# A change to a kernel

A Trainium2 kernel in Tile. Each change is traced through the code before it is run; then its result is given, and at the end why.

## The inputs

The reference program's inputs, by name, type and shape:

~~~text
x: float32 [32, 128, 128]
ctx_1024: float32 [32, 128, 128]
L0_attn_ddlerp_w: float32 [128, 128]
L0_attn_mix_r: float32 [128]
L0_attn_mix_k: float32 [128]
L0_attn_mix_v: float32 [128]
L0_attn_mix_g: float32 [128]
L0_attn_mix_w: float32 [128]
L0_attn_r_w: float32 [128, 128]
L0_attn_k_w: float32 [128, 128]
L0_attn_v_w: float32 [128, 128]
L0_attn_g_w: float32 [128, 128]
L0_attn_w_w: float32 [128, 128]
L0_attn_out_w: float32 [128, 128]
L0_attn_gn_weight: float32 [128]
L0_attn_gn_bias: float32 [128]
L0_xattn_wq_w: float32 [128, 1024]
L0_xattn_wq_b: float32 [1024]
L0_xattn_wk_w: float32 [128, 1024]
L0_xattn_wk_b: float32 [1024]
L0_xattn_wv_w: float32 [128, 1024]
L0_xattn_wv_b: float32 [1024]
L0_xattn_mk: float32 [1, 128, 1024]
L0_xattn_mv: float32 [1, 128, 1024]
L0_xattn_wo_w: float32 [1024, 128]
L0_xattn_wo_b: float32 [128]
L0_ffn_router_w: float32 [8, 128]
L0_ffn_w1: float32 [8, 512, 128]
L0_ffn_b1: float32 [8, 512]
L0_ffn_w2: float32 [8, 128, 512]
L0_ffn_b2: float32 [8, 128]
L1_attn_mask: int32 [2, 256]
L1_attn_Wq: float32 [128, 128]
L1_attn_Wk: float32 [128, 128]
L1_attn_Wv: float32 [128, 128]
L1_attn_gq: float32 [8]
L1_attn_bq: float32 [8]
L1_attn_gk: float32 [8]
L1_attn_bk: float32 [8]
L1_attn_Wo: float32 [128, 128]
L1_attn_bo: float32 [128]
L1_xattn_W_proj: float32 [128, 128]
L1_xattn_b_proj: float32 [128]
L1_ffn_weight: float32 [128, 128]
L1_ffn_bias: float32 [128]
L1_ffn_delta_w: float32 [128, 4]
L1_ffn_delta_act: float32 [1]
~~~

## The kernel

This version passes the check below.

~~~python
import math
from contextlib import ExitStack
import numpy as np
import concourse.bass as bass
import concourse.tile as tile
from concourse import mybir
from concourse._compat import with_exitstack
from concourse.masks import make_identity
F32 = mybir.dt.float32
BF16 = mybir.dt.bfloat16
I32 = mybir.dt.int32
AF = mybir.ActivationFunctionType
ALU = mybir.AluOpType
AX = mybir.AxisListType
PSUM = bass.MemoryType.PSUM
P = 128
NB, T, D = 32, 128, 128
GB = 4
NG = NB // GB
GT = GB * T
H, DH = 16, 8
XH, XD = 16, 64
E, FF = 8, 512
NF = FF // P
NEG = -1e30
LN_EPS = 1e-5
GN_EPS = 0.00064
WINDOW = 64
COLS = {}
for _name, _n in (("mix_r", 1), ("mix_k", 1), ("mix_v", 1), ("mix_g", 1), ("mix_w", 1),
                  ("gn_w", 1), ("gn_b", 1), ("bq", 8), ("bk", 8), ("b1", E * NF),
                  ("gq", 1), ("lbq", 1), ("gk", 1), ("lbk", 1)):
    _at = sum(n for _, n in COLS.values())
    COLS[_name] = (_at, _n)
NCOL = sum(n for _, n in COLS.values())
ROWS = {}
for _name, _n in (("bv", XH * XD), ("wo_b", D), ("bo", D), ("b_proj", D), ("f_b", D), ("d_act", 1)):
    _at = sum(n for _, n in ROWS.values())
    ROWS[_name] = (_at, _n)
NROW = sum(n for _, n in ROWS.values())
RW_DD, RW_K, RW_G, RW_W, RW_OUT, RW_R, RW_V = 0, 1, 2, 3, 4, 5, 5 + DH
NRW = 5 + 2 * DH
@with_exitstack
def decoder_kernel(ctx: ExitStack, tc: tile.TileContext, a: dict, out: bass.AP):
    nc = tc.nc
    vec, act, pool, pe, sync = nc.vector, nc.scalar, nc.gpsimd, nc.tensor, nc.sync
    const = ctx.enter_context(tc.tile_pool(name="const", bufs=1))
    small = ctx.enter_context(tc.tile_pool(name="small", bufs=3))
    work = ctx.enter_context(tc.tile_pool(name="work", bufs=2))
    ps_big = ctx.enter_context(tc.tile_pool(name="ps_big", bufs=2, space=PSUM))
    ps_sm = ctx.enter_context(tc.tile_pool(name="ps_sm", bufs=4, space=PSUM))
    def big(name):
        return ps_big.tile([P, 2, 512], F32, tag="big", name=name)
    def bank(shape, name):
        return ps_sm.tile(shape, F32, tag="sm", name=name)
    def load(name, shape, src):
        t = const.tile(shape, F32, tag=name, name=name)
        sync.dma_start(out=t, in_=src)
        return t
    x = []
    xv = a["x"].rearrange("b t d -> t b d")
    ov = out.rearrange("b t d -> t b d")
    for g in range(NG):
        xg = const.tile([P, GB, D], F32, tag=f"x{g}", name=f"x{g}")
        x.append(xg)
    def load_x(g):
        sync.dma_start(out=x[g], in_=xv[:, g * GB : (g + 1) * GB, :])
    load_x(0)
    layer0 = ExitStack()
    rw_pool = layer0.enter_context(tc.tile_pool(name="rw", bufs=2))
    rw = rw_pool.tile([P, NRW, D], F32, tag="rw", bufs=1, name="rw")
    sync.dma_start(out=rw, in_=a["rw"])
    cols = load("cols", [P, NCOL], a["cols"])
    for g in range(1, NG):
        load_x(g)
    rows = load("rows", [P, NROW], a["rows"].partition_broadcast(P))
    wq = load("wq", [P, XH * XD], a["wq"])
    wk = load("wk", [P, XH * XD], a["wk"])
    wv = load("wv", [P, XH * XD], a["wv"])
    mkT = load("mkT", [P, 8, T], a["mkT"].rearrange("(c p) m -> p c m", p=P))
    mvx = const.tile([P, XH, XD + 1], F32, tag="mvx", name="mvx")
    sync.dma_start(out=mvx[:, :, 0:XD], in_=a["mv"].rearrange("p (h d) -> p h d", d=XD))
    pool.memset(mvx[:, :, XD : XD + 1], 1.0)
    wo = load("wo", [P, 8, D], a["wo"].rearrange("(c p) n -> p c n", p=P))
    rwt = load("rwt", [P, E], a["routerT"])
    b2 = load("b2", [E, D], a["b2"])
    w1 = load("w1", [P, E * FF], a["w1T"])
    w2 = load("w2", [P, NF, E * D], a["w2T"].rearrange("(f p) n -> p f n", p=P))
    wqkv = load("wqkv", [P, 3 * D], a["wqkvT"])
    wproj = load("wproj", [P, 2, D], a["woT"].rearrange("(c p) n -> p c n", p=P))
    fw = load("fw", [P, D], a["fw"])
    fdw = load("fdw", [P, 4], a["fdw"])
    def col(name, i=0):
        at, n = COLS[name]
        assert i < n
        return cols[:, at + i : at + i + 1]
    def row(name):
        at, n = ROWS[name]
        return rows[:, at : at + n]
    ident = const.tile([P, P], F32, tag="ident", name="ident")
    make_identity(nc, ident)
    ident16 = const.tile([P, P], BF16, tag="ident16", name="ident16")
    vec.tensor_copy(ident16, ident)
    hm = const.tile([P, H], F32, tag="hm", name="hm")
    pool.memset(hm, 1.0)
    pool.affine_select(out=hm, in_=hm, pattern=[[-DH, H]], compare_op=ALU.is_ge, fill=0.0,
                       base=0, channel_multiplier=1)
    pool.affine_select(out=hm, in_=hm, pattern=[[DH, H]], compare_op=ALU.is_ge, fill=0.0,
                       base=DH - 1, channel_multiplier=-1)
    gmean = const.tile([P, H], F32, tag="gmean", name="gmean")
    vec.tensor_scalar_mul(gmean, hm, 1.0 / DH)
    hms = const.tile([P, H], F32, tag="hms", name="hms")
    vec.tensor_scalar_mul(hms, hm, 1.0 / math.sqrt(DH))
    center = const.tile([P, H, DH], F32, tag="center", name="center")
    vec.scalar_tensor_tensor(out=center, in0=hm.unsqueeze(2).to_broadcast([P, H, DH]),
                             scalar=-1.0 / DH, in1=ident.rearrange("p (h d) -> p h d", d=DH),
                             op0=ALU.mult, op1=ALU.add)
    causal = const.tile([P, T], BF16, tag="causal", name="causal")
    pool.memset(causal, 0.0)
    pool.affine_select(out=causal, in_=causal, pattern=[[-1, T]], compare_op=ALU.is_ge, fill=NEG,
                       base=0, channel_multiplier=1)
    band = const.tile([P, T], BF16, tag="band", name="band")
    pool.memset(band, 0.0)
    pool.affine_select(out=band, in_=band, pattern=[[-1, T]], compare_op=ALU.is_ge, fill=NEG,
                       base=WINDOW, channel_multiplier=1)
    pool.affine_select(out=band, in_=band, pattern=[[1, T]], compare_op=ALU.is_ge, fill=NEG,
                       base=WINDOW, channel_multiplier=-1)
    mhalf = const.tile([P, P], F32, tag="mhalf", name="mhalf")
    pool.memset(mhalf, -0.5)
    rank = const.tile([P, 1, E], F32, tag="rank", name="rank")
    pool.iota(rank, pattern=[[-1, E]], base=E, channel_multiplier=0,
              allow_small_or_imprecise_dtypes=True)
    def bc(ap, n):
        return ap.unsqueeze(len(ap.shape)).to_broadcast([*ap.shape, n])
    def layernorm(g, tag):
        st = small.tile([P, GB, 6], F32, tag="ln_st", name=f"{tag}_st{g}")
        mvar = small.tile([P, GB, 2], F32, tag="ln_mv", name=f"{tag}_mv{g}")
        for i in range(GB):
            vec.bn_stats(st[:, i], x[g][:, i])
            vec.bn_aggr(mvar[:, i], st[:, i])
        ve = small.tile([P, GB], F32, tag="ln_ve", name=f"{tag}_ve{g}")
        vec.tensor_scalar_add(ve, mvar[:, :, 1], LN_EPS)
        rstd = small.tile([P, GB], F32, tag="ln_rstd", name=f"{tag}_rstd{g}")
        pool.tensor_tensor(rstd, ve, mhalf[:, 0:GB], ALU.pow)
        xn = work.tile([P, GB, D], F32, tag="xn", name=f"{tag}_xn{g}")
        for i in range(GB):
            vec.tensor_scalar(xn[:, i], x[g][:, i], mvar[:, i, 0:1], rstd[:, i : i + 1],
                              ALU.subtract, ALU.mult)
        return xn
    def transposed(src, name):
        ps = bank([P, GB, T], name)
        for i in range(GB):
            pe.transpose(ps[:, i], src[:, i], ident)
        return ps
    def layernorm_T(g, tag):
        ps = transposed(layernorm(g, tag), f"{tag}_xnp{g}")
        xnT = work.tile([P, GB, T], F32, tag="xnT", name=f"{tag}_xnT{g}")
        act.copy(xnT, ps)
        return xnT
    def residual(g, y_ps):
        vec.tensor_add(x[g], x[g], y_ps)
    def add_bias(g, name):
        pool.tensor_add(x[g], x[g], row(name).unsqueeze(1).to_broadcast([P, GB, D]))
    def rwkv(g, wp):
        xp = wp.tile([P, GB, T + 1], F32, tag="xp", name=f"xp{g}")
        pool.memset(xp[:, :, 0:1], 0.0)
        ps = transposed(layernorm(g, "rw"), f"rw_xnp{g}")
        act.copy(xp[:, :, 1 : T + 1], ps)
        xc, xs = xp[:, :, 1 : T + 1], xp[:, :, 0:T]
        def w(i):
            return rw[:, i, :]
        def flat(t):
            return t.rearrange("p b t -> p (b t)")
        dd_ps = bank([P, GB, T], f"dd_ps{g}")
        pe.matmul(dd_ps, w(RW_DD), xs, start=True, stop=True)
        dd = wp.tile([P, GB, T], F32, tag="dd", name=f"dd{g}")
        act.activation(dd, dd_ps, AF.Tanh)
        act.activation(dd, dd, AF.Sigmoid)
        dx = wp.tile([P, GB, T], F32, tag="dx", name=f"dx{g}")
        pool.tensor_sub(dx, xc, xs)
        la = wp.tile([P, GB, T], F32, tag="la", name=f"la{g}")
        lb = wp.tile([P, GB, T], F32, tag="lb", name=f"lb{g}")
        vec.tensor_mul(dd, dd, dx)
        pool.tensor_add(la, xs, dd)
        pool.tensor_sub(lb, dx, dd)
        def lerp(mix):
            t = wp.tile([P, GB, T], F32, tag="lerp", bufs=6, name=f"l_{mix}{g}")
            vec.scalar_tensor_tensor(out=t, in0=lb, scalar=col(mix), in1=la,
                                     op0=ALU.mult, op1=ALU.add)
            return t
        lk, lw = lerp("mix_k"), lerp("mix_w")
        k_ps = bank([P, GB, T], f"k_ps{g}")
        pe.matmul(k_ps, w(RW_K), lk, start=True, stop=True)
        k_sb = wp.tile([P, GB, T], F32, tag="k_sb", name=f"k_sb{g}")
        act.copy(k_sb, k_ps)
        w_ps = bank([P, GB, T], f"w_ps{g}")
        pe.matmul(w_ps, w(RW_W), lw, start=True, stop=True)
        dec = wp.tile([P, GB, T], F32, tag="dec", name=f"dec{g}")
        act.activation(dec, w_ps, AF.Sigmoid)
        pool.tensor_scalar(dec, dec, math.exp(-0.5), 1.0, ALU.mult, ALU.mult)
        pool.memset(dec[:, :, 0:1], 0.0)
        lr, lv, lg = lerp("mix_r"), lerp("mix_v"), lerp("mix_g")
        g_ps = bank([P, GB, T], f"g_ps{g}")
        pe.matmul(g_ps, w(RW_G), lg, start=True, stop=True)
        gate = wp.tile([P, GB, T], F32, tag="gate", name=f"gate{g}")
        act.activation(gate, g_ps, AF.Sigmoid)
        vec.tensor_mul(gate, gate, g_ps)
        cen_ps = bank([P, GB, T], f"cen_ps{g}")
        for j in range(DH):
            vr = big(f"vr{g}_{j}")
            pe.matmul(vr[:, 0], w(RW_V + j), lv, start=True, stop=True)
            pe.matmul(vr[:, 1], w(RW_R + j), lr, start=True, stop=True)
            u = wp.tile([P, GT], F32, tag="u", name=f"u{g}_{j}")
            vec.tensor_mul(u, flat(k_sb), vr[:, 0])
            s = wp.tile([P, GT], F32, tag="s", name=f"s{g}_{j}")
            vec.tensor_tensor_scan(s, flat(dec), u, 0.0, ALU.mult, ALU.add)
            o = wp.tile([P, GT], F32, tag="o", name=f"o{g}_{j}")
            vec.tensor_mul(o, s, vr[:, 1])
            pe.matmul(flat(cen_ps), center.rearrange("p h d -> p (h d)"), o,
                      start=(j == 0), stop=(j == DH - 1))
        cen = wp.tile([P, GB, T], F32, tag="cen", name=f"cen{g}")
        act.copy(cen, cen_ps)
        sq = wp.tile([P, GB, T], F32, tag="sq", name=f"sq{g}")
        act.activation(sq, cen_ps, AF.Square)
        var_ps = bank([P, GB, H], f"var_ps{g}")
        for b in range(GB):
            pe.matmul(var_ps[:, b], sq[:, b], gmean, start=True, stop=True)
        ve = small.tile([P, GB, H], F32, tag="gn_ve", name=f"gn_ve{g}")
        vec.tensor_scalar_add(ve, var_ps, GN_EPS)
        rstd = small.tile([P, GB, H], F32, tag="gn_rstd", name=f"gn_rstd{g}")
        pool.tensor_tensor(rstd, ve, mhalf[:, 0 : GB * H].rearrange("p (b h) -> p b h", b=GB), ALU.pow)
        rexp = wp.tile([P, GB, H, DH], F32, tag="rexp", name=f"rexp{g}")
        pool.tensor_copy(rexp, bc(rstd, DH))
        rs_ps = bank([P, GB, T], f"rs_ps{g}")
        for b in range(GB):
            pe.transpose(rs_ps[:, b], rexp[:, b].rearrange("p h d -> p (h d)"), ident)
        vec.tensor_mul(cen, cen, rs_ps)
        pool.tensor_scalar(cen, cen, col("gn_w"), col("gn_b"), ALU.mult, ALU.add)
        pool.tensor_mul(cen, cen, gate)
        y_ps = bank([P, GB, D], f"rw_y{g}")
        for b in range(GB):
            pe.matmul(y_ps[:, b], cen[:, b], w(RW_OUT), start=True, stop=True)
        residual(g, y_ps)
    def load_ctxT(g):
        t = work.tile([P, GB, T], F32, tag="ctxT", name=f"ctxT{g}")
        sync.dma_start(out=t, in_=a["ctxT"][:, g * GT : (g + 1) * GT].rearrange("p (b t) -> p b t", t=T))
        return t
    def xattn0(g, wp):
        cT = load_ctxT(g)
        xnT = layernorm_T(g, "xa")
        add_bias(g, "wo_b")
        qT, kT = [], []
        for c in range(8):
            q_ps = bank([P, GB, T], f"xq_ps{g}_{c}")
            pe.matmul(q_ps, wq[:, c * P : (c + 1) * P], xnT, start=True, stop=True)
            t = wp.tile([P, GB, T], F32, tag="xqT", bufs=12, name=f"xqT{g}_{c}")
            vec.tensor_scalar(t, q_ps, col("bq", c), 1.0 / math.sqrt(XD), ALU.add, ALU.mult)
            qT.append(t)
            k_ps = bank([P, GB, T], f"xk_ps{g}_{c}")
            pe.matmul(k_ps, wk[:, c * P : (c + 1) * P], cT, start=True, stop=True)
            t = wp.tile([P, GB, T], F32, tag="xkT", bufs=12, name=f"xkT{g}_{c}")
            act.activation(t, k_ps, AF.Identity, bias=col("bk", c))
            kT.append(t)
        y_ps = None
        for b in range(GB):
            n = f"{g}_{b}"
            vx = wp.tile([P, XH, XD + 1], F32, tag="vx", name=f"vx{n}")
            pool.memset(vx[:, :, XD : XD + 1], 1.0)
            v_ps = big(f"v_ps{n}")
            for j in range(2):
                pe.matmul(v_ps[:, j], cT[:, b], wv[:, j * 512 : (j + 1) * 512], start=True, stop=True)
            vec.tensor_add(vx[:, :, 0:XD], v_ps.rearrange("p j (h d) -> p (j h) d", d=XD),
                           row("bv").rearrange("p (h d) -> p h d", d=XD))
            o_sb = wp.tile([P, XH, XD], F32, tag="o_sb", name=f"xo{n}")
            for q4 in range(4):
                m = f"{n}_{q4}"
                sc = big(f"sc{m}")
                for pp in range(2):
                    for par in range(2):
                        r = slice(par * XD, (par + 1) * XD)
                        c = 2 * q4 + pp
                        at = pp * 2 * T
                        pe.matmul(sc[:, par, at : at + T], qT[c][r, b], kT[c][r, b],
                                  start=True, stop=True)
                        pe.matmul(sc[:, par, at + T : at + 2 * T], qT[c][r, b], mkT[r, c],
                                  start=True, stop=True)
                nm = small.tile([P, 2, 2], F32, tag="nm", name=f"nm{m}")
                vec.tensor_reduce(nm, sc.rearrange("p j (c k) -> p j c k", k=2 * T), AX.X, ALU.max,
                                  negate=True)
                e = wp.tile([P, 2, 2, 2, T], F32, tag="e", name=f"e{m}")
                for par in range(2):
                    for pp in range(2):
                        act.activation(e[:, pp, par], sc[:, par, pp * 2 * T : (pp + 1) * 2 * T]
                                       .rearrange("p (c k) -> p c k", k=T),
                                       AF.Exp, bias=nm[:, par, pp : pp + 1])
                eT = wp.tile([P, 4, 2, T], F32, tag="eT", name=f"eT{m}")
                for pp in range(2):
                    tr = bank([P, 2, 2, T], f"tr{m}_{pp}")
                    for par in range(2):
                        for c in range(2):
                            pe.transpose(tr[:, par, c], e[:, pp, par, c], ident)
                    (act.copy if pp else vec.tensor_copy)(eT[:, 2 * pp : 2 * pp + 2], tr)
                av = bank([P, 4, XD + 1], f"av{m}")
                for i in range(4):
                    pe.matmul(av[:, i], eT[:, i, 0], vx[:, 4 * q4 + i], start=True, stop=False)
                    pe.matmul(av[:, i], eT[:, i, 1], mvx[:, 4 * q4 + i], start=False, stop=True)
                rs = small.tile([P, 4], F32, tag="xrs", name=f"xrs{m}")
                vec.reciprocal(rs, av[:, :, XD])
                vec.tensor_mul(o_sb[:, 4 * q4 : 4 * q4 + 4], av[:, :, 0:XD], bc(rs, XD))
            oT = wp.tile([P, 8, T], F32, tag="oT", name=f"xoT{n}")
            of = o_sb.rearrange("p h d -> p (h d)")
            for half in range(2):
                tr = bank([P, 4, T], f"otr{n}_{half}")
                for i in range(4):
                    c = half * 4 + i
                    pe.transpose(tr[:, i], of[:, c * P : (c + 1) * P], ident)
                (act.copy if half else vec.tensor_copy)(oT[:, half * 4 : half * 4 + 4], tr)
            y_ps = bank([P, D], f"xy{n}")
            for c in range(8):
                pe.matmul(y_ps, oT[:, c], wo[:, c], start=(c == 0), stop=(c == 7))
            vec.tensor_add(x[g][:, b], x[g][:, b], y_ps)
    def moe(g, wp):
        xnT = layernorm_T(g, "moe")
        lg_ps = bank([P, GB, E], f"lg_ps{g}")
        for b in range(GB):
            pe.matmul(lg_ps[:, b], xnT[:, b], rwt, start=True, stop=True)
        def st(shape, tag):
            return small.tile(shape, F32, tag=tag, name=f"{tag}{g}")
        lg = st([P, GB, E], "lg")
        vec.tensor_copy(lg, lg_ps)
        def first_max(src, i):
            m = st([P, GB], f"m{i}")
            vec.tensor_reduce(m, src, AX.X, ALU.max)
            hot = st([P, GB, E], f"hot{i}")
            vec.tensor_tensor(hot, src, bc(m, E), ALU.is_equal)
            vec.tensor_mul(hot, hot, rank.to_broadcast([P, GB, E]))
            km = st([P, GB], f"km{i}")
            vec.tensor_reduce(km, hot, AX.X, ALU.max)
            vec.tensor_tensor(hot, hot, bc(km, E), ALU.is_equal)
            return m, hot
        m1, hot1 = first_max(lg, 1)
        rest = st([P, GB, E], "rest")
        vec.scalar_tensor_tensor(out=rest, in0=hot1, scalar=-3e38, in1=lg, op0=ALU.mult, op1=ALU.add)
        m2, hot2 = first_max(rest, 2)
        th = st([P, GB], "th")
        vec.tensor_sub(th, m1, m2)
        act.activation(th, th, AF.Tanh, scale=0.5)
        wa, wb = st([P, GB], "wa"), st([P, GB], "wb")
        vec.tensor_scalar(wa, th, 0.5, 0.5, ALU.mult, ALU.add)
        vec.tensor_scalar(wb, th, -0.5, 0.5, ALU.mult, ALU.add)
        wg = st([P, GB, E], "wg")
        vec.tensor_mul(hot1, hot1, bc(wa, E))
        vec.tensor_mul(hot2, hot2, bc(wb, E))
        vec.tensor_add(wg, hot1, hot2)
        wgT_ps = bank([E, GB, T], f"wgT_ps{g}")
        for b in range(GB):
            pe.transpose(wgT_ps[:, b], wg[:, b], ident)
        wgT = small.tile([E, GB, T], F32, tag="wgT", name=f"wgT{g}")
        act.copy(wgT, wgT_ps)
        b_ps = bank([P, GB, D], f"b2_ps{g}")
        for b in range(GB):
            pe.matmul(b_ps[:, b], wgT[:, b], b2, start=True, stop=True)
        residual(g, b_ps)
        for e in range(E):
            hT = wp.tile([P, NF, GB, T], F32, tag="hT", name=f"hT{g}_{e}")
            for f2 in range(NF // 2):
                h_ps = big(f"h_ps{g}_{e}_{f2}")
                for i in range(2):
                    f = 2 * f2 + i
                    pe.matmul(h_ps[:, i], w1[:, e * FF + f * P : e * FF + (f + 1) * P], xnT,
                              start=True, stop=True)
                    act.activation(hT[:, f].rearrange("p b t -> p (b t)"), h_ps[:, i], AF.Gelu,
                                   bias=col("b1", e * NF + f))
            y_ps = bank([P, GB, D], f"moe_y{g}_{e}")
            for b in range(GB):
                for f in range(NF):
                    pe.matmul(y_ps[:, b], hT[:, f, b], w2[:, f, e * D : (e + 1) * D],
                              start=(f == 0), stop=(f == NF - 1))
            for b in range(GB):
                vec.scalar_tensor_tensor(out=x[g][:, b], in0=y_ps[:, b], scalar=wg[:, b, e : e + 1],
                                         in1=x[g][:, b], op0=ALU.mult, op1=ALU.add)
    def attn16(g, tag, wp, qT, kT, headmask, vx, mask, w_out):
        o_sb = wp.tile([P, GB, H, DH], F32, tag="o16", name=f"{tag}_o{g}")
        for b in range(GB):
            n = f"{tag}{g}_{b}"
            km = wp.tile([P, H, T], F32, tag="km", name=f"km{n}")
            pool.tensor_mul(km, kT[:, b].unsqueeze(1).to_broadcast([P, H, T]), bc(headmask, T))
            eT = wp.tile([P, H, T], F32, tag="eT16", name=f"eT{n}")
            for half in range(2):
                m = f"{n}_{half}"
                sc = big(f"sc{m}")
                for j in range(2):
                    h0 = half * 8 + j * 4
                    scj = sc[:, j].rearrange("p (h k) -> p h k", k=T)
                    pe.matmul(scj, ident16, mask.unsqueeze(1).to_broadcast([P, 4, T]),
                              start=True, stop=False)
                    pe.matmul(scj, qT[:, b], km[:, h0 : h0 + 4], start=False, stop=True)
                scv = sc.rearrange("p j (h k) -> p (j h) k", k=T)
                nm = small.tile([P, 8], F32, tag="nm16", name=f"nm{m}")
                vec.tensor_reduce(nm, scv, AX.X, ALU.max, negate=True)
                e = wp.tile([P, 8, T], F32, tag="e16", name=f"e{m}")
                vec.tensor_add(e, scv, bc(nm, T))
                act.activation(e, e, AF.Exp)
                for j in range(2):
                    tr = bank([P, 4, T], f"tr{m}_{j}")
                    for i in range(4):
                        pe.transpose(tr[:, i], e[:, 4 * j + i], ident)
                    h0 = half * 8 + j * 4
                    act.copy(eT[:, h0 : h0 + 4], tr)
            av = bank([P, H, DH + 1], f"av{n}")
            for h in range(H):
                pe.matmul(av[:, h], eT[:, h], vx[:, b, h], start=True, stop=True)
            rs = small.tile([P, H], F32, tag="rs16", name=f"rs{n}")
            vec.reciprocal(rs, av[:, :, DH])
            vec.tensor_mul(o_sb[:, b], av[:, :, 0:DH], bc(rs, DH))
        ps = transposed(o_sb.rearrange("p b h d -> p b (h d)"), f"{tag}_otr{g}")
        oT = wp.tile([P, GB, T], F32, tag="oT16", name=f"{tag}_oT{g}")
        act.copy(oT, ps)
        y_ps = bank([P, GB, D], f"{tag}_y{g}")
        for b in range(GB):
            pe.matmul(y_ps[:, b], oT[:, b], w_out, start=True, stop=True)
        residual(g, y_ps)
    def attn1(g, wp):
        xnT = layernorm_T(g, "sa")
        add_bias(g, "bo")
        qk = wp.tile([P, GB, 2 * H, DH], F32, tag="qk", name=f"qk{g}")
        vx = wp.tile([P, GB, H, DH + 1], F32, tag="vx16", name=f"sa_vx{g}")
        pool.memset(vx[:, :, :, DH : DH + 1], 1.0)
        for b in range(GB):
            ps = bank([P, 3 * H, DH], f"qkv_ps{g}_{b}")
            pe.matmul(ps.rearrange("p h d -> p (h d)"), xnT[:, b], wqkv, start=True, stop=True)
            act.copy(qk[:, b], ps[:, 0 : 2 * H])
            vec.tensor_copy(vx[:, b, :, 0:DH], ps[:, 2 * H : 3 * H])
        ng = GB * 2 * H
        qkv = qk.rearrange("p b h d -> p (b h) d")
        mean = small.tile([P, ng], F32, tag="qk_mean", name=f"qk_mean{g}")
        vec.tensor_reduce(mean, qkv, AX.X, ALU.add)
        vec.tensor_scalar_mul(mean, mean, 1.0 / DH)
        vec.tensor_sub(qkv, qkv, bc(mean, DH))
        sq = wp.tile([P, ng, DH], F32, tag="qk_sq", name=f"qk_sq{g}")
        act.activation(sq, qkv, AF.Square)
        var = small.tile([P, ng], F32, tag="qk_var", name=f"qk_var{g}")
        vec.tensor_reduce(var, sq, AX.X, ALU.add)
        vec.tensor_scalar(var, var, 1.0 / DH, LN_EPS, ALU.mult, ALU.add)
        rstd = small.tile([P, ng], F32, tag="qk_rstd", name=f"qk_rstd{g}")
        pool.tensor_tensor(rstd, var, mhalf[:, 0:ng], ALU.pow)
        vec.tensor_mul(qkv, qkv, bc(rstd, DH))
        res = []
        for i, (gg, bb) in enumerate((("gq", "lbq"), ("gk", "lbk"))):
            ps = transposed(qk[:, :, i * H : (i + 1) * H].rearrange("p b h d -> p b (h d)"), f"qkT{i}_ps{g}")
            t = wp.tile([P, GB, T], F32, tag=f"qkT{i}", name=f"qkT{i}_{g}")
            vec.tensor_scalar(t, ps, col(gg), col(bb), ALU.mult, ALU.add)
            res.append(t)
        return lambda: attn16(g, "sa", wp, res[0], res[1], hm, vx, causal, wproj[:, 0])
    def xattn1(g, wp):
        cT = load_ctxT(g)
        cx = wp.tile([P, GB, D], F32, tag="cx", name=f"cx{g}")
        sync.dma_start(out=cx, in_=a["ctx"].rearrange("b t d -> t b d")[:, g * GB : (g + 1) * GB])
        vx = wp.tile([P, GB, H, DH + 1], F32, tag="vx16", name=f"wa_vx{g}")
        pool.memset(vx[:, :, :, DH : DH + 1], 1.0)
        for b in range(GB):
            pool.tensor_copy(vx[:, b, :, 0:DH], cx[:, b].rearrange("p (h d) -> p h d", d=DH))
        xnT = layernorm_T(g, "wa")
        add_bias(g, "b_proj")
        return lambda: attn16(g, "wa", wp, xnT, cT, hms, vx, band, wproj[:, 1])
    RND = 0.5 * 1.5 * 2.0**23
    def quantise(src, nblk, factor, wp, tag):
        amax = small.tile([P, nblk], F32, tag=f"{tag}_amax", name=f"{tag}_amax")
        vec.tensor_reduce(amax, src, AX.X, ALU.max, apply_absolute_value=True)
        vec.tensor_scalar_max(amax, amax, 1e-30)
        vec.tensor_single_scalar(amax.bitcast(I32), amax.bitcast(I32), 0x7F800000, ALU.bitwise_and)
        scale = small.tile([P, nblk], F32, tag=f"{tag}_scale", name=f"{tag}_scale")
        factor(scale, amax)
        inv = small.tile([P, nblk], F32, tag=f"{tag}_inv", name=f"{tag}_inv")
        vec.reciprocal(inv, scale)
        shape = [P, nblk, 32]
        t = wp.tile(shape, F32, tag=f"{tag}_t", name=f"{tag}_t")
        vec.tensor_mul(t, src, bc(inv, 32))
        vec.tensor_scalar(t, t, 6.0, -6.0, ALU.min, ALU.max)
        c = wp.tile(shape, F32, tag=f"{tag}_c", name=f"{tag}_c")
        vec.tensor_single_scalar(c.bitcast(I32), t.bitcast(I32), 0x7F800000, ALU.bitwise_and)
        vec.tensor_scalar(c, c, 1.0, 4.0, ALU.max, ALU.min)
        vec.scalar_tensor_tensor(out=t, in0=c, scalar=RND, in1=t, op0=ALU.mult, op1=ALU.add)
        vec.scalar_tensor_tensor(out=t, in0=c, scalar=-RND, in1=t, op0=ALU.mult, op1=ALU.add)
        vec.tensor_mul(t, t, bc(scale, 32))
        return t
    def delta_factor(src, n, tag):
        f = const.tile([P, n], F32, tag=tag, name=tag)
        act.activation(f, src, AF.Tanh, scale=4.0)
        act.activation(f, f, AF.Exp, scale=0.5 * math.log(2.0))
        vec.tensor_scalar_mul(f, f, 0.25)
        return f
    def ffn_weights(wp):
        wf = delta_factor(fdw, 4, "fw_f")
        af = delta_factor(row("d_act"), 1, "fa_f")
        w_q = quantise(fw.rearrange("p (n k) -> p n k", k=32), 4,
                       lambda o, i: vec.tensor_mul(o, i, wf), wp, "fwq")
        ps = bank([P, P], "fwq_ps")
        pe.transpose(ps, w_q.rearrange("p n k -> p (n k)"), ident)
        wqT = const.tile([P, P], F32, tag="fwqT", name="fwqT")
        vec.tensor_copy(wqT, ps)
        return wqT, af
    def ffn(g, wp, wqT, af):
        xn = layernorm(g, "ff")
        add_bias(g, "f_b")
        y = quantise(xn.rearrange("p b (n k) -> p (b n) k", k=32), GB * 4,
                     lambda o, i: vec.tensor_scalar_mul(o, i, af), wp, "fx")
        ps = transposed(y.rearrange("p (b n) k -> p b (n k)", b=GB), f"fyT_ps{g}")
        yT = wp.tile([P, GB, T], F32, tag="fyT", name=f"fyT{g}")
        act.copy(yT, ps)
        y_ps = bank([P, GB, D], f"fy_ps{g}")
        for b in range(GB):
            pe.matmul(y_ps[:, b], yT[:, b], wqT, start=True, stop=True)
        residual(g, y_ps)
    with layer0:
        for g in range(NG):
            rwkv(g, rw_pool)
    for name, layer in (("xattn0", xattn0), ("moe", moe)):
        with tc.tile_pool(name=name, bufs=2) as wp:
            for g in range(NG):
                layer(g, wp)
    for name, layer in (("attn1", attn1), ("xattn1", xattn1)):
        with tc.tile_pool(name=name, bufs=2) as wp:
            attend = layer(0, wp)
            for g in range(NG):
                following = layer(g + 1, wp) if g + 1 < NG else None
                attend()
                attend = following
    with tc.tile_pool(name="ffn", bufs=2) as wp:
        wqT, af = ffn_weights(wp)
        for g in range(NG):
            ffn(g, wp, wqT, af)
            sync.dma_start(out=ov[:, g * GB : (g + 1) * GB, :], in_=x[g])
def _layout(i):
    f = {k: np.asarray(v) for k, v in i.items()}
    def per_head(w, j):
        return np.repeat(w.reshape(H, DH, D)[:, j], DH, axis=0).T
    r_w, v_w = f["L0_attn_r_w"], f["L0_attn_v_w"]
    rw = [f[f"L0_attn_{n}"].T for n in ("ddlerp_w", "k_w", "g_w", "w_w", "out_w")]
    rw += [per_head(r_w, j) for j in range(DH)] + [per_head(v_w, j) for j in range(DH)]
    c = {f"mix_{m}": f[f"L0_attn_mix_{m}"] for m in "rkvgw"}
    c |= {"gn_w": f["L0_attn_gn_weight"], "gn_b": f["L0_attn_gn_bias"],
          "bq": f["L0_xattn_wq_b"], "bk": f["L0_xattn_wk_b"], "b1": f["L0_ffn_b1"],
          "gq": np.tile(f["L1_attn_gq"], H), "lbq": np.tile(f["L1_attn_bq"], H),
          "gk": np.tile(f["L1_attn_gk"], H), "lbk": np.tile(f["L1_attn_bk"], H)}
    r = {"bv": f["L0_xattn_wv_b"], "wo_b": f["L0_xattn_wo_b"], "bo": f["L1_attn_bo"],
         "b_proj": f["L1_xattn_b_proj"], "f_b": f["L1_ffn_bias"], "d_act": f["L1_ffn_delta_act"]}
    got = {
        "x": f["x"],
        "ctx": f["ctx_1024"],
        "ctxT": f["ctx_1024"].reshape(NB * T, D).T,
        "rw": np.stack(rw, axis=1),
        "cols": np.concatenate([c[n].reshape(-1, P).T for n in COLS], axis=1),
        "rows": np.concatenate([r[n].reshape(-1) for n in ROWS]),
        "wq": f["L0_xattn_wq_w"],
        "wk": f["L0_xattn_wk_w"],
        "wv": f["L0_xattn_wv_w"],
        "mkT": f["L0_xattn_mk"][0].T,
        "mv": f["L0_xattn_mv"][0],
        "wo": f["L0_xattn_wo_w"],
        "routerT": f["L0_ffn_router_w"].T,
        "b2": f["L0_ffn_b2"],
        "w1T": f["L0_ffn_w1"].reshape(E * FF, D).T,
        "w2T": f["L0_ffn_w2"].transpose(2, 0, 1).reshape(FF, E * D),
        "wqkvT": np.concatenate([f[f"L1_attn_W{n}"].T for n in "qkv"], axis=1),
        "woT": np.concatenate([f["L1_attn_Wo"].T, f["L1_xattn_W_proj"].T], axis=0),
        "fw": f["L1_ffn_weight"],
        "fdw": f["L1_ffn_delta_w"],
    }
    return {n: np.ascontiguousarray(v) for n, v in got.items()}
def kernel(**inputs):
    import concourse.bacc as bacc
    from concourse.bass_utils import run_bass_kernel_spmd as run
    nc = bacc.Bacc("TRN2", target_bir_lowering=False, num_devices=1)
    arrays, aps = {}, {}
    for name, v in _layout(inputs).items():
        arrays[f"in_{name}"] = v
        aps[name] = nc.dram_tensor(f"in_{name}", v.shape, mybir.dt.from_np(v.dtype), kind="ExternalInput").ap()
    out = nc.dram_tensor("out_0", (NB, T, D), F32, kind="ExternalOutput").ap()
    with tile.TileContext(nc) as tc:
        decoder_kernel(tc, aps, out)
    r = run(nc, [arrays], core_ids=[0])
    return r.results[0]["out_0"]
~~~

## The check

Each version is built for the chip and then run in the instruction-level simulator with its race detector on. The run must end, and the outputs must be finite and agree with the reference within bounds. A version can fail by a data race, a semaphore race, a deadlock, NaN or inf, wrong values, a read of memory that it has not written, or a refusal by the build. The simulator fills memory that was never written with NaN and refuses most reads of bytes that still belong to an earlier tile. Tile gives a tile its slot at its first write; tiles of one tag take their slots in the order in which the code first writes them, while other ready work may be reordered; a deadlock over slots is found when the kernel is built.

## Change 1, to the kernel above

~~~diff
--- before.py
+++ after.py
@@ -28,7 +28,7 @@
 WINDOW = 64
 COLS = {}
 for _name, _n in (("mix_r", 1), ("mix_k", 1), ("mix_v", 1), ("mix_g", 1), ("mix_w", 1),
-                  ("gn_w", 1), ("gn_b", 1), ("bq", 8), ("bk", 8), ("b1", E * NF),
+                  ("gn_w", 1), ("gn_b", 1), ("bq", 8), ("bk", 8),
                   ("gq", 1), ("lbq", 1), ("gk", 1), ("lbk", 1)):
     _at = sum(n for _, n in COLS.values())
     COLS[_name] = (_at, _n)
@@ -38,6 +38,9 @@
     _at = sum(n for _, n in ROWS.values())
     ROWS[_name] = (_at, _n)
 NROW = sum(n for _, n in ROWS.values())
+CAP = NB * T
+BLK = 2 * P
+NBLK = (2 * CAP + E * (BLK - 1)) // BLK
 RW_DD, RW_K, RW_G, RW_W, RW_OUT, RW_R, RW_V = 0, 1, 2, 3, 4, 5, 5 + DH
 NRW = 5 + 2 * DH
 @with_exitstack
@@ -84,8 +87,6 @@
     wo = load("wo", [P, 8, D], a["wo"].rearrange("(c p) n -> p c n", p=P))
     rwt = load("rwt", [P, E], a["routerT"])
     b2 = load("b2", [E, D], a["b2"])
-    w1 = load("w1", [P, E * FF], a["w1T"])
-    w2 = load("w2", [P, NF, E * D], a["w2T"].rearrange("(f p) n -> p f n", p=P))
     wqkv = load("wqkv", [P, 3 * D], a["wqkvT"])
     wproj = load("wproj", [P, 2, D], a["woT"].rearrange("(c p) n -> p c n", p=P))
     fw = load("fw", [P, D], a["fw"])
@@ -130,6 +131,27 @@
     rank = const.tile([P, 1, E], F32, tag="rank", name="rank")
     pool.iota(rank, pattern=[[-1, E]], base=E, channel_multiplier=0,
               allow_small_or_imprecise_dtypes=True)
+    ut = const.tile([P, P], BF16, tag="ut", name="ut")
+    pool.memset(ut, 1.0)
+    pool.affine_select(out=ut, in_=ut, pattern=[[1, P]], compare_op=ALU.is_ge, fill=0.0,
+                       base=-1, channel_multiplier=-1)
+    ones16 = const.tile([P, P], BF16, tag="ones16", name="ones16")
+    pool.memset(ones16, 1.0)
+    region = const.tile([P, 1, E], F32, tag="region", name="region")
+    pool.iota(region, pattern=[[CAP, E]], base=0, channel_multiplier=0,
+              allow_small_or_imprecise_dtypes=True)
+    blkno = const.tile([1, NBLK, 1], F32, tag="blkno", name="blkno")
+    pool.iota(blkno, pattern=[[1, NBLK]], base=0, channel_multiplier=0,
+              allow_small_or_imprecise_dtypes=True)
+    dram = ctx.enter_context(tc.tile_pool(name="dram", bufs=1, space=bass.MemoryType.DRAM))
+    xreg = dram.tile([E * CAP, D], F32, tag="xreg", name="xreg")
+    yblk = dram.tile([NBLK * BLK, D], F32, tag="yblk", name="yblk")
+    zero = const.tile([P, 2048], F32, tag="zero", name="zero")
+    pool.memset(zero, 0.0)
+    for e in range(E):
+        act.dma_start(out=xreg[e * CAP : (e + 1) * CAP, :].rearrange("(p r) d -> p (r d)", p=P)
+                      .rearrange("p (a n) -> p a n", n=2048),
+                      in_=zero.unsqueeze(1).to_broadcast([P, CAP * D // P // 2048, 2048]))
     def bc(ap, n):
         return ap.unsqueeze(len(ap.shape)).to_broadcast([*ap.shape, n])
     def layernorm(g, tag):
@@ -319,13 +341,22 @@
             for c in range(8):
                 pe.matmul(y_ps, oT[:, c], wo[:, c], start=(c == 0), stop=(c == 7))
             vec.tensor_add(x[g][:, b], x[g][:, b], y_ps)
-    def moe(g, wp):
-        xnT = layernorm_T(g, "moe")
+    wgt = const.tile([P, NB, 2], F32, tag="wgt", name="wgt")
+    slot = const.tile([P, 2, NB], I32, tag="slot", name="slot")
+    place = const.tile([P, 2, NB], F32, tag="place", name="place")
+    hots = const.tile([P, 2, NB, E], F32, tag="hots", name="hots")
+    taken = const.tile([P, NB + 1, E], BF16, tag="taken", name="taken")
+    pool.memset(taken[:, 0], 0.0)
+    def route(g):
+        xn = layernorm(g, "moe")
+        ps = transposed(xn, f"moe_xnp{g}")
+        xnT = work.tile([P, GB, T], F32, tag="xnT", name=f"moe_xnT{g}")
+        act.copy(xnT, ps)
         lg_ps = bank([P, GB, E], f"lg_ps{g}")
         for b in range(GB):
             pe.matmul(lg_ps[:, b], xnT[:, b], rwt, start=True, stop=True)
-        def st(shape, tag):
-            return small.tile(shape, F32, tag=tag, name=f"{tag}{g}")
+        def st(shape, tag, dt=F32):
+            return small.tile(shape, dt, tag=tag, name=f"{tag}{g}")
         lg = st([P, GB, E], "lg")
         vec.tensor_copy(lg, lg_ps)
         def first_max(src, i):
@@ -345,13 +376,34 @@
         th = st([P, GB], "th")
         vec.tensor_sub(th, m1, m2)
         act.activation(th, th, AF.Tanh, scale=0.5)
-        wa, wb = st([P, GB], "wa"), st([P, GB], "wb")
+        b0 = g * GB
+        wa, wb = wgt[:, b0 : b0 + GB, 0], wgt[:, b0 : b0 + GB, 1]
         vec.tensor_scalar(wa, th, 0.5, 0.5, ALU.mult, ALU.add)
         vec.tensor_scalar(wb, th, -0.5, 0.5, ALU.mult, ALU.add)
-        wg = st([P, GB, E], "wg")
-        vec.tensor_mul(hot1, hot1, bc(wa, E))
-        vec.tensor_mul(hot2, hot2, bc(wb, E))
-        vec.tensor_add(wg, hot1, hot2)
+        wg, w2nd = st([P, GB, E], "wg"), st([P, GB, E], "w2nd")
+        vec.tensor_mul(wg, hot1, bc(wa, E))
+        vec.tensor_mul(w2nd, hot2, bc(wb, E))
+        vec.tensor_add(wg, wg, w2nd)
+        both = st([P, GB, E], "both", BF16)
+        vec.tensor_add(both, hot1, hot2)
+        for b in range(GB):
+            vec.tensor_add(taken[:, b0 + b + 1], taken[:, b0 + b], both[:, b])
+        pl_ps = bank([P, GB, E], f"pl_ps{g}")
+        pe.matmul(pl_ps, ut, both, start=True, stop=False)
+        pe.matmul(pl_ps, ones16, taken[:, b0 : b0 + GB], start=False, stop=True)
+        pl = st([P, GB, E], "pl")
+        vec.tensor_add(pl, pl_ps, region.to_broadcast([P, GB, E]))
+        for i, hot in enumerate((hot1, hot2)):
+            vec.tensor_copy(hots[:, i, b0 : b0 + GB], hot)
+            vec.tensor_mul(hot, hot, pl)
+            at = place[:, i, b0 : b0 + GB]
+            vec.tensor_reduce(at, hot, AX.X, ALU.add)
+            vec.tensor_copy(slot[:, i, b0 : b0 + GB], at)
+        for b in range(GB):
+            for i in range(2):
+                pool.indirect_dma_start(
+                    out=xreg, out_offset=bass.IndirectOffsetOnAxis(ap=slot[:, i, b0 + b : b0 + b + 1], axis=0),
+                    in_=xn[:, b], in_offset=None)
         wgT_ps = bank([E, GB, T], f"wgT_ps{g}")
         for b in range(GB):
             pe.transpose(wgT_ps[:, b], wg[:, b], ident)
@@ -361,23 +413,83 @@
         for b in range(GB):
             pe.matmul(b_ps[:, b], wgT[:, b], b2, start=True, stop=True)
         residual(g, b_ps)
-        for e in range(E):
-            hT = wp.tile([P, NF, GB, T], F32, tag="hT", name=f"hT{g}_{e}")
-            for f2 in range(NF // 2):
-                h_ps = big(f"h_ps{g}_{e}_{f2}")
-                for i in range(2):
-                    f = 2 * f2 + i
-                    pe.matmul(h_ps[:, i], w1[:, e * FF + f * P : e * FF + (f + 1) * P], xnT,
-                              start=True, stop=True)
-                    act.activation(hT[:, f].rearrange("p b t -> p (b t)"), h_ps[:, i], AF.Gelu,
-                                   bias=col("b1", e * NF + f))
-            y_ps = bank([P, GB, D], f"moe_y{g}_{e}")
-            for b in range(GB):
-                for f in range(NF):
-                    pe.matmul(y_ps[:, b], hT[:, f, b], w2[:, f, e * D : (e + 1) * D],
-                              start=(f == 0), stop=(f == NF - 1))
-            for b in range(GB):
-                vec.scalar_tensor_tensor(out=x[g][:, b], in0=y_ps[:, b], scalar=wg[:, b, e : e + 1],
+    def block_table():
+        n_ps = bank([P, E], "n_ps")
+        pe.matmul(n_ps, ones16, taken[:, NB], start=True, stop=True)
+        def st(shape, tag, dt=F32):
+            return const.tile(shape, dt, tag=tag, name=tag)
+        nb_i = st([P, E], "nb_i", I32)
+        vec.tensor_scalar_add(nb_i, n_ps, BLK - 1.0)
+        vec.tensor_single_scalar(nb_i, nb_i, BLK.bit_length() - 1, ALU.arith_shift_right)
+        end = st([P, 1, E + 1], "end")
+        vec.memset(end[:, :, 0:1], 0.0)
+        vec.tensor_copy(end[:, 0, 1:], nb_i)
+        for e in range(1, E):
+            vec.tensor_add(end[:, :, e + 1 : e + 2], end[:, :, e + 1 : e + 2], end[:, :, e : e + 1])
+        ends = end[0:1, :, 1:].to_broadcast([1, NBLK, E])
+        past = st([1, NBLK, E], "past")
+        vec.tensor_tensor(past, blkno.to_broadcast([1, NBLK, E]), ends, ALU.is_ge)
+        ex = st([1, NBLK], "ex")
+        vec.tensor_reduce(ex, past, AX.X, ALU.add)
+        vec.tensor_scalar_min(ex, ex, E - 1.0)
+        vec.tensor_mul(past, past, ends)
+        first = st([1, NBLK], "first")
+        vec.tensor_reduce(first, past, AX.X, ALU.max)
+        vec.tensor_sub(first, blkno[:, :, 0], first)
+        vec.tensor_scalar_mul(first, first, float(BLK))
+        vec.scalar_tensor_tensor(out=first, in0=ex, scalar=float(CAP), in1=first, op0=ALU.mult, op1=ALU.add)
+        vec.tensor_scalar_mul(ex, ex, float(P))
+        tab = st([1, 2, NBLK], "tab", I32)
+        vec.tensor_copy(tab[:, 0], first)
+        vec.tensor_copy(tab[:, 1], ex)
+        move = st([P, 1, E], "move")
+        vec.tensor_scalar_mul(move, end[:, :, 0:E], float(BLK))
+        vec.tensor_sub(move, move, region)
+        hv = hots.rearrange("p i b e -> p (i b) e")
+        vec.tensor_mul(hv, hv, move.to_broadcast([P, 2 * NB, E]))
+        by = st([P, 2 * NB], "by")
+        vec.tensor_reduce(by, hv, AX.X, ALU.add)
+        vec.tensor_add(by, by, place.rearrange("p i b -> p (i b)"))
+        vec.tensor_copy(slot.rearrange("p i b -> p (i b)"), by)
+        return tab
+    stored = []
+    def expert_block(j, tab, wp):
+        with tc.issue_after(stored[-4].ins) if j >= 4 else ExitStack():
+            row0 = sync.value_load(tab[0:1, 0, j : j + 1], min_val=0, max_val=E * CAP - BLK)
+            wrow = sync.value_load(tab[0:1, 1, j : j + 1], min_val=0, max_val=(E - 1) * P)
+        wt = wp.tile([P, 2 * FF + NF], F32, tag="wt", bufs=3, name=f"wt{j}")
+        sync.dma_start(out=wt, in_=a["wexp"][bass.ds(wrow, P), :])
+        xr = wp.tile([P, 2, D], F32, tag="xr", bufs=3, name=f"xr{j}")
+        sync.dma_start(out=xr, in_=xreg[bass.ds(row0, BLK), :].rearrange("(c p) d -> p c d", p=P))
+        tr = bank([P, 2, P], f"xr_ps{j}")
+        for c in range(2):
+            pe.transpose(tr[:, c], xr[:, c], ident)
+        xT = wp.tile([P, 2, P], F32, tag="xT", name=f"xT{j}")
+        vec.tensor_copy(xT, tr)
+        hT = wp.tile([P, NF, BLK], F32, tag="hT", name=f"hT{j}")
+        h_ps = big(f"h_ps{j}").rearrange("p a (c t) -> p (a c) t", t=BLK)
+        for f in range(NF):
+            pe.matmul(h_ps[:, f], wt[:, f * P : (f + 1) * P], xT.rearrange("p c t -> p (c t)"),
+                      start=True, stop=True)
+            act.activation(hT[:, f], h_ps[:, f], AF.Gelu, bias=wt[:, 2 * FF + f : 2 * FF + f + 1])
+        y_ps = bank([P, 2, D], f"moe_y{j}")
+        for c in range(2):
+            for f in range(NF):
+                pe.matmul(y_ps[:, c], hT[:, f, c * P : (c + 1) * P], wt[:, FF + f * P : FF + (f + 1) * P],
+                          start=(f == 0), stop=(f == NF - 1))
+        yr = wp.tile([P, 2, D], F32, tag="yr", name=f"yr{j}")
+        vec.tensor_copy(yr, y_ps)
+        stored.append(sync.dma_start(out=yblk[j * BLK : (j + 1) * BLK, :].rearrange("(c p) d -> p c d", p=P),
+                                     in_=yr))
+    def combine(g, wp):
+        for b in range(GB):
+            for i in range(2):
+                at = g * GB + b
+                yg = wp.tile([P, D], F32, tag="yg", bufs=8, name=f"yg{at}_{i}")
+                pool.indirect_dma_start(
+                    out=yg, out_offset=None, in_=yblk,
+                    in_offset=bass.IndirectOffsetOnAxis(ap=slot[:, i, at : at + 1], axis=0))
+                vec.scalar_tensor_tensor(out=x[g][:, b], in0=yg, scalar=wgt[:, at, i : i + 1],
                                          in1=x[g][:, b], op0=ALU.mult, op1=ALU.add)
     def attn16(g, tag, wp, qT, kT, headmask, vx, mask, w_out):
         o_sb = wp.tile([P, GB, H, DH], F32, tag="o16", name=f"{tag}_o{g}")
@@ -515,10 +627,16 @@
     with layer0:
         for g in range(NG):
             rwkv(g, rw_pool)
-    for name, layer in (("xattn0", xattn0), ("moe", moe)):
-        with tc.tile_pool(name=name, bufs=2) as wp:
-            for g in range(NG):
-                layer(g, wp)
+    with tc.tile_pool(name="xattn0", bufs=2) as wp:
+        for g in range(NG):
+            xattn0(g, wp)
+            route(g)
+    with tc.tile_pool(name="moe", bufs=2) as wp:
+        tab = block_table()
+        for j in range(NBLK):
+            expert_block(j, tab, wp)
+        for g in range(NG):
+            combine(g, wp)
     for name, layer in (("attn1", attn1), ("xattn1", xattn1)):
         with tc.tile_pool(name=name, bufs=2) as wp:
             attend = layer(0, wp)
@@ -540,7 +658,7 @@
     rw += [per_head(r_w, j) for j in range(DH)] + [per_head(v_w, j) for j in range(DH)]
     c = {f"mix_{m}": f[f"L0_attn_mix_{m}"] for m in "rkvgw"}
     c |= {"gn_w": f["L0_attn_gn_weight"], "gn_b": f["L0_attn_gn_bias"],
-          "bq": f["L0_xattn_wq_b"], "bk": f["L0_xattn_wk_b"], "b1": f["L0_ffn_b1"],
+          "bq": f["L0_xattn_wq_b"], "bk": f["L0_xattn_wk_b"],
           "gq": np.tile(f["L1_attn_gq"], H), "lbq": np.tile(f["L1_attn_bq"], H),
           "gk": np.tile(f["L1_attn_gk"], H), "lbk": np.tile(f["L1_attn_bk"], H)}
     r = {"bv": f["L0_xattn_wv_b"], "wo_b": f["L0_xattn_wo_b"], "bo": f["L1_attn_bo"],
@@ -560,8 +678,10 @@
         "wo": f["L0_xattn_wo_w"],
         "routerT": f["L0_ffn_router_w"].T,
         "b2": f["L0_ffn_b2"],
-        "w1T": f["L0_ffn_w1"].reshape(E * FF, D).T,
-        "w2T": f["L0_ffn_w2"].transpose(2, 0, 1).reshape(FF, E * D),
+        "wexp": np.concatenate(
+            [f["L0_ffn_w1"].transpose(0, 2, 1),
+             f["L0_ffn_w2"].transpose(0, 2, 1).reshape(E, NF, P, D).transpose(0, 2, 1, 3).reshape(E, P, FF),
+             f["L0_ffn_b1"].reshape(E, NF, P).transpose(0, 2, 1)], axis=2).reshape(E * P, 2 * FF + NF),
         "wqkvT": np.concatenate([f[f"L1_attn_W{n}"].T for n in "qkv"], axis=1),
         "woT": np.concatenate([f["L1_attn_Wo"].T, f["L1_xattn_W_proj"].T], axis=0),
         "fw": f["L1_ffn_weight"],
~~~

### Trace

1. Hunks in order.
   - `COLS` loses `b1`.
   - `CAP`, `BLK` and `NBLK` appear.
   - The `w1` and `w2` loads go.
   - New const tiles are `ut`, `ones16`, `region`, `blkno` and `zero`. The DRAM tiles `xreg` and `yblk` are new, with eight zeroing DMAs on the act queue.
   - `moe` becomes `route`, with `wgt`, `slot`, `place`, `hots` and `taken`, PSUM tile `pl_ps` (tag "sm"), and scatters on gpsimd.
   - `block_table`, `expert_block` and `combine` are new.
   - The driver runs `route(g)` inside the xattn0 pool.
   - `_layout` packs `wexp`.

2. Constants. `CAP` = 32·128 = 4096, `BLK` = 256, `NBLK` = (8192 + 8·255)//256 = 10232//256 = 39. The sum of ceil(n_e/256) is at most (8192 + 2040)/256, so at most 39 blocks. `xreg` has 32768 rows and `yblk` has 9984.

3. Does space grow? The removed weights free 16 + 16 KiB per partition. `zero` adds 8 KiB, `hots` 2 KiB, and the tables a few KiB. The moe pool holds `wt` at 1028·4·3, about 12 KiB, and `hT` at 4·256·4·2 = 8 KiB, where the old `hT` took 16 KiB. The constant part shrinks, so no sum is needed. PSUM keeps its 2×2 + 4 banks.

4. Zeroing. Each slice [4096, 128] becomes [128, 4096], then [128, 2, 2048]. The source broadcast count is 4096·128/128/2048 = 2, so the shapes match. `for e in range(E)` covers every row of `xreg`, so padding rows read later hold 0. The scatters write the same DRAM tile afterwards, and Tile orders accesses to its tiles. The Trainium skill gives no ordering between DMAs except the completion semaphore, which Tile supplies here.

5. Prefix sum. `ut` keeps 1 where -1 - p + q >= 0, so q > p. `pe.matmul(pl_ps, ut, both, start=True, stop=False)` gives row q the count of earlier partitions. `ones16` with `taken[:, b0 : b0 + GB]` adds all tokens of earlier batches.
   - Trip g=0, b=0: `taken[:, 0]` is memset to 0, so place equals the prefix.
   - b=1: `taken[:, 1]` = both[0].
   - g=7, b=3 reads `taken[:, 31]` and writes `taken[:, 32]`.

   All operands are bf16, holding integers up to 32, hence exact. Sums reach at most 4096 in fp32. Both matmuls cover the same 32 columns of one bank, and the first one clears the bits.

6. Are scatter indices unique? `hot1` and `hot2` are different experts, because `rest` pushes the first winner down by 3e38. Within an expert, (b, p) order gives distinct positions. `vec.tensor_mul(hot, hot, pl)` and the add reduction yield e·4096 + position, at most 32767. `hots` is copied before that multiplication, and `wg` is formed earlier still. Each scatter has 128 distinct rows, so the warning about repeated destinations does not bite.

7. Source lifetime. The scatters read `xn`, tag "xn" with two slots. The next layernorm that reuses the slot must wait for the DMAs; they depend on `xn`, `slot` and `xreg`, so no cycle forms. The small tags keep three slots, and their readers all lie inside the same `route`. The writes to `wgt`, `place` and `slot` are disjoint slices by g.

8. Table by hand. Suppose n_0 = 300 and n_1 = 0. `nb_i` = (300 + 255) >> 8 = 2, then 255 >> 8 = 0; `BLK.bit_length() - 1` is 8. The operand of the shift is int32, written by the preceding add. `end` = 0, 2, 2, …; the loop from e=1 accumulates in order.
   - Block 0: `past` is all 0, ex = 0, first = 0, row 0.
   - Block 1: row 256.
   - Block 2: past for experts 0 and 1, ex = 2, first = 2 - 2 = 0, row 8192.

   The empty expert is skipped correctly.

9. Do blocks past the total run out of bounds? The total is at least 32, so j - total is at most 6. `ex` clamps to 7, giving row 28672 + 6·256 = 30208 at most, below `E * CAP - BLK` = 32512. Those rows are zeros or tokens, hence finite, and no slot points to their outputs. `ex` is scaled by `P` only after its use with `CAP`; the weight row is at most 896.

10. Slot rewrite. `move` = 256·end[e] - 4096·e, and `by` adds place, giving 256·end[e] + position, below 9984. `end` holds the counts on all partitions, because `ones16` has 128 columns. Overwriting `slot` waits for the scatters that read it, as a tracked write after read.

11. `expert_block`. At j=4 `stored` has four entries, so `stored[-4]` is store 0; at j=38 it is store 34. Could SP lock up? Load j waits for slot j-3 of `wt`, freed by matmuls of block j-3. Those need `yr` and PSUM progress, and `yr` j-3 needs store j-5, which the edge of j-1 already places before the load of j-1. Issuing load j before stores j-3 to j-1 therefore waits on nothing behind it. The edge also bounds live registers to a few blocks. The builder's register limit is not printed.

12. Expert arithmetic. `h_ps` becomes four 256-column pieces, two per bank; no piece crosses a bank. Gelu on piece 0 and the matmul into piece 1 share a bank, and Tile's bank tracking serialises that pair. Piece 1's `start` clears bits only, and piece 0 is already complete. In `y_ps`, group c=0 ends before c=1 starts. The bias `wt[:, 2 * FF + f : 2 * FF + f + 1]` is [P, 1].

13. `wexp`. w1 (E, FF, D) turns to (E, D, FF), so `wt[:, f * P : …]` is the stationary operand with D on partitions. w2 (E, D, FF) becomes (E, P, NF·D), with piece f at FF + f·128. b1 becomes (E, P, NF). The width is 512 + 512 + 4 = 1028, equal to `2 * FF + NF`, and the rows number 1024. `c` and `COLS` both lose `b1`; no `col("b1"` is left.

14. `combine`. Stores use "(c p) d" and loads use the same, so row order is kept. All 39 blocks are stored before a gather of the whole `yblk`. `yg` has eight slots with one reader each. Bias b2 is added once, in `route`, after `xn` was taken.

15. Operand legality. GpSimd touches no PSUM in the new code; `pl` and `nb_i` are read from PSUM by VectorE, one PSUM input each. The [1, …] tiles all start at partition 0. int32 conversions hold integers below 2^24. `value_load` reads `tab`, written fully by two copies.

16. Weighing. No fault was followed to a failure. The riskiest access is the dynamic read `xreg[bass.ds(row0, BLK), :]`, closed by the full zeroing loop and by the clamp on `ex`. What remains open is unprinted builder behaviour on registers and dynamic DRAM tiles. The forecast is that the version passes.

Verdict before the run: it passes the check (chance of passing: 77 in 100).

### Result

The version passed the check. It also gave the right result on a Trainium2 chip.

## Why change 1 passed

A near version produced NaN or inf:

~~~text
NonfiniteError: xreg_165 has 23296 nan elements, 71.09375%
~~~

From that version to this one (the hunks that bear on the fault; 6 others are left out):

~~~diff
--- before.py
+++ after.py
@@ -146,5 +146,11 @@
     dram = ctx.enter_context(tc.tile_pool(name="dram", bufs=1, space=bass.MemoryType.DRAM))
     xreg = dram.tile([E * CAP, D], F32, tag="xreg", name="xreg")
-    yreg = dram.tile([E * CAP, D], F32, tag="yreg", name="yreg")
+    yblk = dram.tile([NBLK * BLK, D], F32, tag="yblk", name="yblk")
+    zero = const.tile([P, 2048], F32, tag="zero", name="zero")
+    pool.memset(zero, 0.0)
+    for e in range(E):
+        act.dma_start(out=xreg[e * CAP : (e + 1) * CAP, :].rearrange("(p r) d -> p (r d)", p=P)
+                      .rearrange("p (a n) -> p a n", n=2048),
+                      in_=zero.unsqueeze(1).to_broadcast([P, CAP * D // P // 2048, 2048]))
     def bc(ap, n):
         return ap.unsqueeze(len(ap.shape)).to_broadcast([*ap.shape, n])
~~~

The easiest place to break is the padding of an expert's last block. `expert_block` always reads 256 rows, `xreg[bass.ds(row0, BLK), :]`, while the scatters in `route` write only the rows of routed tokens. Blocks past the total read expert 7's rows, possibly beyond its tokens. The deciding rule comes from the check: memory never written holds NaN.

The loop `for e in range(E)` with `act.dma_start(out=xreg[e * CAP : (e + 1) * CAP, :]...` writes zeros over all 8·4096 rows. The scatters then write the same DRAM tile, and Tile orders the two. Padding rows are therefore finite. Their outputs reach only rows of `yblk` that no `slot` names.

The near version lacks `zero` and that loop. Its message names `xreg`, and 23296 / 0.7109375 = 32768 = 256·128, exactly one block. 23296 / 128 = 182 unwritten rows, so 74 rows had been written: a partly filled block. The message does not say which block or expert, so which one it was stays unknown. The printed hunk also replaces `yreg` by `yblk`, which supplies no bytes of `xreg`; the other six hunks are not printed.

The trace in hindsight. The forecast was right. Step 4 decided it: the zeroing covers every row of `xreg` before the scatters; step 9 applied this to blocks past the total. Step 15 misnames its operands: "`pl` and `nb_i` are read from PSUM"; the PSUM tiles are `pl_ps` and `n_ps`, while `pl` and `nb_i` are the SBUF outputs. The numbers of the other steps recount correctly. Steps 11 and 16 left the builder's register limit and dynamic DRAM tiles open; the pass settles both for this version, and the chip result was right too.

To carry over. When a gather into fixed-size blocks replaces dense work, check who writes the padding rows of each partly filled or surplus block before the whole block is read.
